# A change to a kernel

A Trainium2 kernel in Tile. Each change is traced through the code before it is run; then its result is given, and at the end why.

## The inputs

From the reference program:

~~~python
kernel_name = 'mk_prb_d2_jaxref_r8_9703f1'
~~~

The reference program's inputs, by name, type and shape:

~~~text
L0_attn_x: float32 [4, 256, 512]
L0_attn_Wq_d: float32 [512, 12]
L0_attn_bq_d: float32 [12]
L0_attn_W_qk: float32 [12, 128]
L0_attn_b_qk: float32 [128]
L0_attn_Wkv_d: float32 [512, 4]
L0_attn_bkv_d: float32 [4]
L0_attn_Wv_u: float32 [4, 512]
L0_attn_bv_u: float32 [512]
L0_attn_Wo: float32 [512, 512]
L0_attn_bo: float32 [512]
L0_ffn_W_gate: float16 [1792, 512]
L0_ffn_W_up: float16 [1792, 512]
L0_ffn_W_down: float16 [512, 1792]
L1_attn_in_proj_w: float32 [512, 2048]
L1_attn_conv_w: float32 [1024, 4]
L1_attn_conv_b: float32 [1024]
L1_attn_x_proj_w: float32 [64, 1024]
L1_attn_dt_proj_w: float32 [1024, 32]
L1_attn_dt_bias: float32 [1024]
L1_attn_A_log: float32 [1024, 16]
L1_attn_D_param: float32 [1024]
L1_attn_out_proj_w: float32 [512, 1024]
L1_attn_dt_ln_w: float32 [32]
L1_attn_B_ln_w: float32 [16]
L1_attn_C_ln_w: float32 [16]
L1_ffn_base_W: float32 [512, 512]
L1_ffn_router_W: float32 [8, 512]
L1_ffn_lora_A: float32 [8, 512, 16]
L1_ffn_lora_B: float32 [8, 16, 512]
~~~

## The kernel

This version passes the check below. Parts that the changes do not touch are left out, as marked.

~~~python
from contextlib import ExitStack
import concourse.bass as bass
import concourse.tile as tile
from concourse import mybir
from concourse._compat import with_exitstack
F16 = mybir.dt.float16
F32 = mybir.dt.float32
F32R = mybir.dt.float32r
AF = mybir.ActivationFunctionType
ALU = mybir.AluOpType
AX = mybir.AxisListType
PSUM = bass.MemoryType.PSUM
DRAM = bass.MemoryType.DRAM
P = 128
B, S, D = 4, 256, 512
T = B * S
NTB = T // P
HC = D // P
NH, KVL, QL = 32, 4, 12
M = 1792
MC = M // P
DIN, NST, KC, RK = 1024, 16, 4, 32
DC = DIN // P
NE, LR = 8, 16
NG = 4
NB = P // NG
LN_EPS = 1e-5
RMS_EPS = 1e-6
C_ID, C_REP, C_MK, C_MQ, C_REV, C_BLK, C_END = 0, 128, 256, 260, 264, 280, 344
V_CW, V_CB, V_DB, V_AL, V_D, V_END = 0, 4, 5, 6, 22, 23
# ... lines 31 to 55 left out
):
    nc = tc.nc
    mm = nc.tensor.matmul
    ctx.enter_context(tc.manual_schedule())
    keep = ctx.enter_context(tc.tile_pool(name="keep", bufs=1))
    x = keep.tile([P, NTB, D], F32, name="x")
    cst = keep.tile([P, C_END], F32, name="cst")
    def load_block(tb, eng):
        eng.dma_start(x[:, tb, :], x_d[tb * P : (tb + 1) * P, :])
# ... lines 65 to 71 left out
    eps = keep.tile([P, 3], F32, name="eps")
# ... lines 73 to 76 left out
    psmm = ctx.enter_context(tc.tile_pool(name="psmm", bufs=3, space=PSUM))
    ps0 = ExitStack()
    pssc = ps0.enter_context(tc.tile_pool(name="pssc", bufs=2, space=PSUM))
    psav = ps0.enter_context(tc.tile_pool(name="psav", bufs=1, space=PSUM))
    pre = ctx.enter_context(tc.tile_pool(name="pre", bufs=1, side="right"))
    att = ExitStack()
    ap1 = att.enter_context(tc.tile_pool(name="att", bufs=1, side="right"))
    wlat = ap1.tile([P, HC, 40], F32, name="wlat")
    nc.sync.dma_start(wlat[:, :, 0:32], wlat_d[:, :, 0:32])
    nc.sync.dma_start(wlat[:, :, 32:40], wlat_d[:, :, QL : QL + 8])
    wqk = ap1.tile([QL, 1 + 2 * P], F32, name="wqk")
    nc.sync.dma_start(wqk, wqk_d)
    blat = ap1.tile([P, 3], F32, name="blat")
    nc.sync.dma_start(blat, blat_d)
    mat = l0.enter_context(tc.tile_pool(name="mat", bufs=1))
    m_att = mat.tile([P, 2, D], F32, name="m_att")
    live = {}
    fold = ExitStack()
    make = fold.enter_context(tc.tile_pool(name="fold", bufs=1))
    bo = mat.tile([1, D + P], F32, name="bo")
    idh = ident.rearrange("p (g h r) -> p g h r", g=4, h=4)
    zq = make.tile([P, 4, 4 + P], F32, name="zq")
    nc.gpsimd.memset(zq, 0.0)
    zs = make.tile([40, P], F32, name="zs")
    nc.gpsimd.memset(zs, 0.0)
    zz = make.tile([40, S], F32, name="zz")
    nc.gpsimd.memset(zz, 0.0)
    selq = ap1.tile([P, 4, 4 + P], F32R, name="selq")
    selk = ap1.tile([40, P], F32R, name="selk")
    ks = ap1.tile([40, S], F32R, name="ks")
    mask = ap1.tile([P, 8], F32, name="mask")
    bhalf = ap1.tile([P, 2], F32, name="bhalf")
    zk = ap1.tile([P, NTB, 56], F32, name="zk")
    nc.gpsimd.memset(zk, 0.0)
    mpl2 = []
    for i in range(2):
        t = ap1.tile([P, 2, 4, 32], F32, name=f"mpl{i}")
# ... lines 114 to 134 left out
    def masks():
        nc.vector.tensor_reduce(
            mask, ident.rearrange("p (h r) -> p r h", h=4)[:, 16:24, :], AX.X, ALU.add
        )
        nc.vector.tensor_scalar_mul(mask, mask, -1.0)
        nc.vector.tensor_scalar_mul(bhalf, blat[:, 0:2], 1.0 / KVL**0.5)
    def fold_load():
        live["wvt"] = ffn.tile([P, 4, P], F32, tag="g", name="wvt", bufs=2)
        nc.sync.dma_start(live["wvt"], wvt_d)
        live["wo"] = ap1.tile([P, 4, D], F32, tag="pe", name="wo", bufs=2)
        nc.sync.dma_start(live["wo"], wo_d)
        nc.sync.dma_start(bo, bo_d)
    def fold_att(hf):
        wvt, wo = live["wvt"], live["wo"]
        pm = psmm.tile([P, D], F32, tag="mm", name="pm")
        for c in range(2):
            mm(pm, lhsT=wvt[:, 2 * hf + c, :], rhs=wo[:, 2 * hf + c, :],
               start=(c == 0), stop=(c == 1 and hf == 1))
        if hf == 0:
            mm(pm, lhsT=bo[:, D : D + P], rhs=bo[:, 0:D], start=False, stop=True)
        nc.scalar.copy(m_att[:, hf, :], pm)
    tok = {}
    def ln_begin(th):
        tok[th] = (
            ap1.tile([P, HC, 512], F32, tag="pe", name="xnT", bufs=2),
            tuple(ffn.tile([P, HC, 512], F32R, tag=f"x{n}", name=f"x{n}") for n in ("hi", "lo")),
            ap1.tile([P, 4, 2], F32, tag="ln_mv", name="mv"),
            ap1.tile([P, 4], F32, tag="ln_rs", name="rs"),
        )
    def ln_stats(th, i):
        mv = tok[th][2]
        st = ap1.tile([P, 6], F32, tag="ln_st", name="st", bufs=2)
        nc.vector.bn_stats(st, x[:, 4 * th + i, :])
        nc.vector.bn_aggr(mv[:, i, :], st)
    def ln_root(th, i, n):
        mv, rs = tok[th][2:]
        nc.scalar.activation(rs[:, i : i + n], mv[:, i : i + n, 1], AF.Sqrt, bias=eps[:, 0:1])
    def ln_scale(th, i, n):
        mv, rs = tok[th][2:]
        if th == 0 or i == 0:
            m = n if th == 0 else 4
            nc.vector.reciprocal(rs[:, i : i + m], rs[:, i : i + m])
        for k in range(i, i + n):
            xn = ap1.tile([P, D], F32, tag="ln_xn", name="xn", bufs=2)
            nc.vector.tensor_scalar(
                xn, x[:, 4 * th + k, :], mv[:, k, 0:1], rs[:, k : k + 1], ALU.subtract, ALU.mult
            )
            tok[th, k] = xn
    def ln_scale_act(th, i, n):
        mv, rs = tok[th][2:]
        sh = ap1.tile([P, 4], F32, tag="ln_sh", name="sh")
        nc.vector.scalar_tensor_tensor(
            sh[:, 0:n], mv[:, i : i + n, 0], -1.0, rs[:, i : i + n], ALU.mult, ALU.mult
        )
        for k in range(i, i + n):
            xn = ap1.tile([P, D], F32, tag="ln_xn", name="xn", bufs=2)
            nc.scalar.activation(xn, x[:, 4 * th + k, :], AF.Identity, bias=sh[:, k - i : k - i + 1],
                                 scale=rs[:, k : k + 1])
            tok[th, k] = xn
    def ln_turn(th, i):
        xnT, (hi, lo) = tok[th][:2]
        pt = psmm.tile([P, HC, P], F32, tag="mm", name="pt")
        for hc in range(HC):
            nc.tensor.transpose(pt[:, hc, :], tok[th, i][:, hc * P : (hc + 1) * P], ident)
        w = slice(i * P, (i + 1) * P)
        nc.scalar.copy(hi[:, :, w], pt)
        nc.scalar.copy(xnT[:, :, w], pt)
        tok[th, i] = pt
    def ln_rest(th, i):
        hi, lo = tok[th][1]
        w = slice(i * P, (i + 1) * P)
        nc.vector.tensor_tensor(lo[:, :, w], tok[th, i], hi[:, :, w].bitcast(F32), ALU.subtract)
    xns, first_ln = {}, {}
    def pre_stats(i):
        if i == 0:
            first_ln["mv"] = ap1.tile([P, 4, 2], F32, tag="ln_mv", name="mv")
            first_ln["rs"] = ap1.tile([P, 4], F32, tag="ln_rs", name="rs")
        st = ap1.tile([P, 6], F32, tag="ln_st", name="st", bufs=2)
        nc.vector.bn_stats(st, x[:, i, :])
        nc.vector.bn_aggr(first_ln["mv"][:, i, :], st)
    def pre_scale():
        mv, rs = first_ln["mv"], first_ln["rs"]
        nc.scalar.activation(rs[:, 0:2], mv[:, 0:2, 1], AF.Sqrt, bias=eps[:, 0:1])
        nc.vector.reciprocal(rs[:, 0:2], rs[:, 0:2])
        nc.vector.scalar_tensor_tensor(
            rs[:, 2:4], mv[:, 0:2, 0], -1.0, rs[:, 0:2], ALU.mult, ALU.mult
        )
        for i in range(2):
            first_ln[i] = ap1.tile([P, D], F32, tag="ln_xn", name="xn", bufs=2)
            nc.scalar.activation(first_ln[i], x[:, i, :], AF.Identity, bias=rs[:, 2 + i : 3 + i],
                                 scale=rs[:, i : i + 1])
        nc.scalar.preload_act_table_set("exp_and_others")
    def pre_turn(i):
        if i == 0:
            xns[0] = pre.tile([P, HC, S], F32, tag="xn1T", name="xn1T")
        pt = psmm.tile([P, HC, P], F32, tag="mm", name="pt")
        for hc in range(HC):
            nc.tensor.transpose(pt[:, hc, :], first_ln[i][:, hc * P : (hc + 1) * P], ident)
        nc.scalar.copy(xns[0][:, :, i * P : (i + 1) * P], pt)
    qs, kms = {}, {}
    def latents(b):
        xnT = tok[b // 2][0][:, :, b % 2 * S : (b % 2 + 1) * S]
        pl = psmm.tile([P, 2, S], F32, tag="mm", name="pl")
# ... lines 238 to 240 left out
        kT = ap1.tile([8, S], F32, tag="kT", name="kT")
        nc.scalar.activation(kT, pl[32:40, 0, :], AF.Identity, bias=blat[32:40, 2:3])
        nc.scalar.copy(ks[0:8, :], kT)
        cq = ap1.tile([P, 512], F32, tag="rd", name="cq")[:QL, 0:S]
# ... lines 245 to 248 left out
        kms[b] = ap1.tile([P, S], F32R, tag="km", name="km", bufs=2)
        p = psmm.tile([P, S], F32, tag="mm", name="pkm")
        mm(p, lhsT=selk, rhs=ks, start=True, stop=True)
        nc.scalar.copy(kms[b], p)
        yield
        pq = psmm.tile([P, 2, S], F32, tag="mm", name="pq")
        q8 = ap1.tile([P, 2, S], F32, tag="q8", name="q8")
# ... lines 256 to 258 left out
        for hf in range(2):
            nc.scalar.activation(q8[:, hf, :], pq[:, hf, :], AF.Identity,
                                 bias=bhalf[:, hf : hf + 1], scale=1.0 / KVL**0.5)
        part = [ap1.tile([P, 2, S], F32R, tag=f"q{n}", name=f"q{n}") for n in ("hi", "lo")]
        nc.scalar.copy(part[0], q8)
        yield
        nc.vector.tensor_tensor(part[1], q8, part[0].bitcast(F32), ALU.subtract)
        pz = psmm.tile([P, 2, P], F32, tag="mm", name="pz")
        for i in range(2):
            mm(pz[:, i, :], lhsT=kT[:, i * P : (i + 1) * P], rhs=ident[0:8, :], start=True, stop=True)
        nc.vector.tensor_copy(zk[:, 2 * b : 2 * b + 2, 24:32], pz[:, :, 0:8])
        yield
        qg = ap1.tile([P, 4, 2, S], F32R, tag="qg", name="qg", bufs=2)
        qs[b] = qg
        for gq in range(4):
            p = psmm.tile([P, 2, S], F32, tag="mm", name="pqg")
# ... lines 275 to 278 left out
            nc.scalar.copy(qg[:, gq], p)
            yield
    def rows(h):
        return slice(32 * h, 32 * h + 32)
    def scores_max(b, k, hp):
        gq, qb = k // 2, k % 2
        sc = pssc.tile([P, 2, 512], F32, tag="sc", name="sc")
        for hf in range(2):
            for i in range(2):
                w = rows(2 * hp + i)
                mm(sc[:, i, hf * S : (hf + 1) * S], lhsT=qs[b][w, gq, hf, qb * P : (qb + 1) * P],
                   rhs=kms[b][w], start=True, stop=True)
        nc.vector.tensor_reduce(
            mpl2[b % 2][:, qb, 2 * hp : 2 * hp + 2, 16 + 2 * gq : 18 + 2 * gq],
            sc.rearrange("p i (f k) -> p i f k", f=2), AX.X, ALU.max,
        )
    def put_max(b, gq):
        pm = psmm.tile([P, S], F32, tag="mm", name="pmT")
# ... lines 297 to 301 left out
        for hf in range(2):
            g = 2 * gq + hf
            q = qs[b][:, gq, hf, :]
            nc.vector.scalar_tensor_tensor(
                q, pm, mask[:, g : g + 1], q.bitcast(F32), ALU.mult, ALU.add
            )
    avs, pes = {}, {}
    def attend(b, k, t):
        c, h4 = k // 4, k % 4
        if t == 0:
            pes[b, k] = ap1.tile([P, 4, 512], F32, tag="pe", name="pe", bufs=2)
        sc = pssc.tile([P, 2, 512], F32, tag="sc", name="scT")
        for j in range(2):
            gq = 2 * t + j
            w = rows(gq ^ h4)
            mm(sc[:, j, :], lhsT=kms[b][w, c * P : (c + 1) * P], rhs=qs[b][w, gq],
               start=True, stop=True)
        nc.scalar.activation(pes[b, k][:, 2 * t : 2 * t + 2, :], sc, AF.Exp)
    def weigh(b, k):
        c, h4 = k // 4, k % 4
        if k == 0:
            avs[b] = psav.tile([P, 2, S], F32, tag="av", name="av")
        for gq in range(4):
            h = gq ^ h4
            mm(avs[b][32 * gq : 32 * gq + 32].rearrange("p a b -> p (a b)"),
               lhsT=zk[:, 2 * b + c, 24 - 8 * h : 56 - 8 * h], rhs=pes[b, k][:, gq, :],
               start=(c == 0 and h4 == 0), stop=(c == 1 and h4 == 3))
    def normalize(b):
        o8 = ffn.tile([P, 2, S], F32, tag="o8", name="o8")
        nc.scalar.copy(o8, avs[b])
        yield
        pd = psmm.tile([P, 2, S], F32, tag="mm", name="pden")
        mm(pd.rearrange("p a b -> p (a b)"), lhsT=rep, rhs=o8.rearrange("p a b -> p (a b)"),
           start=True, stop=True)
        rd = ffn.tile([P, 2, S], F32, tag="rd", name="rd")
        yield
        for i in range(4):
            w = slice(i * S // 4, (i + 1) * S // 4)
            nc.vector.reciprocal(rd[:, :, w], pd[:, :, w])
            nc.vector.tensor_tensor(
                o8ns[b // 2][:, :, b % 2 * S + i * S // 4 : b % 2 * S + (i + 1) * S // 4],
                o8[:, :, w], rd[:, :, w], ALU.mult,
            )
            yield
    o8ns, hids, wgus = {}, {}, {}
    NW = 2 * MC
    def load_w(i):
        if i < 2 * NW:
            t = ffn.tile([P, HC, P], F32R, tag="wgu", name="wgu", bufs=4)
            nc.gpsimd.dma_start(t, wgu_d[i % NW // 2, :, i % 2])
            wgus[i] = t
    def gate_up(th):
        hi, lo = hids[th]
        xs = tok[th][1]
        for m in range(MC):
            for k in range(2):
                i = th * NW + 2 * m + k
                load_w(i + 3)
                if th == 0 and k == 0 and m % 2 == 1:
                    nc.gpsimd.dma_start(wd[:, m - 1 : m + 1, :], wd_d[:, m - 1 : m + 1, :])
                ps = psmm.tile([P, 512], F32, tag="mm", name="pg" if k == 0 else "pu")
                for hc in range(HC):
# ... lines 364 to 366 left out
                    if hc < HC - 1:
                        yield
                if k == 0:
                    g = ffn.tile([P, 512], F32, tag="g", name="g", bufs=2)
                    nc.scalar.activation(g, ps, AF.Tanh, scale=0.5)
                    nc.vector.scalar_tensor_tensor(g, g, 1.0, ps, ALU.add, ALU.mult)
                else:
                    nc.vector.scalar_tensor_tensor(g, g, 0.5, ps, ALU.mult, ALU.mult)
                    nc.scalar.copy(hi[:, m, :], g)
                    nc.gpsimd.tensor_tensor(lo[:, m, :], g, hi[:, m, :].bitcast(F32), ALU.subtract)
                yield
    def down(th, i):
        tb = 4 * th + i
        po = psmm.tile([P, D], F32, tag="mm", name="po")
        for hf in range(2):
            mm(po, lhsT=o8ns[th][:, hf, i * P : (i + 1) * P], rhs=m_att[:, hf, :],
               start=(hf == 0), stop=False)
        yield
        for m in range(MC):
            for j in range(2):
                mm(po, lhsT=hids[th][j][:, m, i * P : (i + 1) * P], rhs=wd[:, m, :],
                   start=False, stop=(m == MC - 1 and j == 1))
            if m < MC - 1 or th:
                yield
        if tb < 5:
            nc.vector.tensor_tensor(x[:, tb, :], x[:, tb, :], po, ALU.add)
        else:
            live["last", tb] = po
        yield
    def add_last(tb):
        nc.vector.tensor_tensor(x[:, tb, :], x[:, tb, :], live.pop(("last", tb)), ALU.add)
    def go(gen, n=1000):
        for _ in range(n):
            if next(gen, 1) == 1:
                break
    def hidden(th):
        o8ns[th] = hid.tile([P, 2, 512], F32, tag="o8n", name="o8n")
        hids[th] = tuple(
            hid.tile([P, MC, 512], F32R, tag=f"h{n}", name=f"h{n}") for n in ("hi", "lo")
        )
    def attention(b, ff, after, step, side=()):
# ... lines 408 to 435 left out
    hid = l0.enter_context(tc.tile_pool(name="hid", bufs=1))
    ffs = ExitStack()
    ffn = ffs.enter_context(tc.tile_pool(name="ffn", bufs=1))
# ... lines 439 to 460 left out
    wd = hid.tile([P, MC, D], F32R, name="wd")
# ... lines 462 to 464 left out
    def maxima(b, pieces, second, side=()):
        side = dict(side)
        for k in range(8):
            for hp in range(2):
                scores_max(b, k, hp)
            for f, *args in side.get(k, ()):
                f(*args)
            go(ff, pieces[k])
            if k in (3, 5, 7):
                put_max(b, k // 2 - 1)
            go(second, 1)
        go(second)
# ... lines 477 to 482 left out
    attention(1, ff, False, 3, {
        0: [(next, norm), (ln_begin, 1)], 1: [(next, norm), (ln_stats, 1, 0)], 2: [(next, norm)],
        3: [(next, norm), (ln_stats, 1, 1)], 4: [(next, norm), (ln_stats, 1, 2)],
        5: [(next, norm), (ln_stats, 1, 3)], 7: [(ln_root, 1, 0, 4), (ln_scale, 1, 0, 2)],
    })
    go(ff, 1)
    weigh(1, 7)
    norm = normalize(1)
    next(norm)
    go(ff)
    ff = (0 for i in range(4) for _ in down(0, i))
    go(ff, 4)
    for n in (1, 2, 2):
        for _ in range(n):
            next(norm)
        go(ff, 3)
    for i in range(4):
# ... lines 500 to 517 left out
    norm = normalize(2)
    attention(3, ff, False, 5, {k: [(next, norm)] for k in range(6)})
    go(ff, 1)
    weigh(3, 7)
    att.close()
    we = ctx.enter_context(tc.tile_pool(name="we", bufs=1, side="right"))
    def weights(d, c0, eng=nc.sync):
        t = we.tile([P, 2, HC, P], F32, tag="w_in", name="w_in", bufs=3)
        eng.dma_start(t, d[:, c0 : c0 + 2])
        return t
    w_of = {("x", 0, 0): weights(inx_d, 0)}
    vec = we.tile([P, DC, V_END], F32, name="vec")
    nc.sync.dma_start(vec, vec_d)
    xpw = we.tile([P, DC, 64], F32, name="xpw")
    lnw = we.tile([64, 1], F32, name="lnw")
    dtw = we.tile([RK, DIN], F32, name="dtw")
    norm = normalize(3)
    next(norm)
    go(ff, 4)
    for _ in norm:
# ... lines 538 to 543 left out
    w1 = ctx.enter_context(tc.tile_pool(name="w1", bufs=1, side="right"))
    psx = ctx.enter_context(tc.tile_pool(name="psx", bufs=1, space=PSUM))
    psy = ctx.enter_context(tc.tile_pool(name="psy", bufs=1, space=PSUM))
    psb = ctx.enter_context(tc.tile_pool(name="psb", bufs=1, space=PSUM))
    scr = ctx.enter_context(tc.tile_pool(name="scr", bufs=4, space=DRAM))
    HALF = DC // 2
    NP = DC // 2
    NU = NST // NG
    PER = DC * NU
    xcs, nrms, dts, szs, crows = {}, {}, {}, {}, {}
    al = w1.tile([P, NG, DC, NST], F32, tag="u", name="al")
    def load_rest():
        for n in range(NG):
            for k in range(NG):
                nc.sync.dma_start(
                    al[n * NB : (n + 1) * NB, k],
                    vec_d[k * NB : (k + 1) * NB, :, V_AL : V_AL + NST],
                )
        nc.sync.dma_start(xpw, xp_d)
        nc.sync.dma_start(lnw, lnw_d)
        nc.sync.dma_start(dtw, dtw_d)
    aneg = w1.tile([P, DC, NG, NU], F32, name="aneg")
    stack = w1.tile([P, NB], F32, name="stack")
    bcsel = w1.tile([64, 2, NU, P], F32, name="bcsel")
    nc.vector.tensor_copy(
        bcsel.rearrange("p k g (n j) -> p (k g n) j", n=NG),
        ident[0:64, RK : RK + 2 * NST].unsqueeze(2).to_broadcast([64, 2 * NST, NB]),
    )
    nc.vector.tensor_reduce(stack, ident.rearrange("p (n j) -> p j n", n=NG), AX.X, ALU.add)
    dgs = w1.tile([P, DC, P], F32, name="dgs")
    pads = []
    for i in range(2):
        t = w1.tile([P, 2, KC - 1 + S], F32, name=f"pad{i}")
        nc.gpsimd.memset(t[:, :, 0 : KC - 1], 0.0)
        pads.append(t)
    decay = []
    made = {}
    early = mybir.DependencyInfo(mybir.DependencyClass.Sync, mybir.DependencyReason.DATA)
    def decay_tile(pool):
        t = pool.tile([P, NG, S], F32, name=f"decay{len(decay)}")
        nc.gpsimd.memset(t[:, :, 0:1], 0.0)
        decay.append(t)
    decay_tile(w1)
    ysum = psy.tile([P, S], F32, name="ysum")
    brow = [psb.tile([P, 2, S], F32, name=f"brow{i}") for i in range(2)]
    def odd(b):
        return act if b % 2 else w1
    def exp_set():
        nc.scalar.preload_act_table_set("natural_log_exp_and_others")
    def inv_root(out, v, e):
        nc.scalar.activation(out, v, AF.Ln, bias=e)
        nc.scalar.activation(out, out, AF.Exp, scale=-0.5)
    def norm_stats(b):
        mv = w1.tile([P, 2, 2], F32, tag="mv1", name="mv1", bufs=2)
        for i in range(2):
            st = w1.tile([P, 6], F32, tag="st1", name="st1", bufs=2)
            nc.vector.bn_stats(st, x[:, 2 * b + i, :])
            nc.vector.bn_aggr(mv[:, i, :], st)
        rs = w1.tile([P, 2], F32, tag="rsn", name="rsn", bufs=2)
        inv_root(rs, mv[:, :, 1], eps[:, 0:1])
        live["ln", b] = mv, rs
    def norm_scale(b):
        mv, rs = live["ln", b]
        sh = w1.tile([P, 2], F32, tag="sh1", name="sh1", bufs=2)
        nc.vector.scalar_tensor_tensor(sh, mv[:, :, 0], -1.0, rs, ALU.mult, ALU.mult)
        out = []
        for i in range(2):
            t = w1.tile([P, D], F32, tag="xnt", name="xnt", bufs=2)
            nc.scalar.activation(t, x[:, 2 * b + i, :], AF.Identity, bias=sh[:, i : i + 1],
                                 scale=rs[:, i : i + 1])
            out.append(t)
        live["xnt", b] = out
    def norm_turn(b, i):
        pt = psmm.tile([P, HC, P], F32, tag="mm", name="pt")
        for hc in range(HC):
            nc.tensor.transpose(pt[:, hc, :], live["xnt", b][i][:, hc * P : (hc + 1) * P], ident)
        live["pt", b, i] = pt
    act, late_w = None, {}
    def norm_copy(b, i):
        if i == 0:
            xns[b] = (act if b % 2 else pre).tile([P, HC, S], F32, tag="xn1T", name="xn1T")
        nc.scalar.copy(xns[b][:, :, i * P : (i + 1) * P], live["pt", b, i])
    def px_mm(b, p, i):
        if i == 0:
            live["px", b, p] = psmm.tile([P, 2, S], F32, tag="mm", name="px")
        w, px = w_of["x", b, p], live["px", b, p]
        for hc in range(HC):
            mm(px[:, i, :], lhsT=w[:, i, hc, :], rhs=xns[b][:, hc, :],
               start=(hc == 0), stop=(hc == HC - 1))
    both = ((1, 0), (1, 3), (2, 1), (2, 3), (3, 1), (3, 3))
    def conv_in(b, p):
        px = live["px", b, p]
        if p == 0:
            xcs[b] = (act if b % 3 else w1).tile([P, DC, S], F32, tag=f"xc{b % 3}", name="xc")
        nc.scalar.copy(pads[p % 2][:, :, KC - 1 :], px)
        v = [vec[:, 2 * p + i, :] for i in range(2)]
        if b:
            dg = live["dg"] = w1.tile([P, KC, P], F32, tag="dg", name="dg")
            for k in range(KC):
                nc.scalar.activation(dg[:, k, :], ident, AF.Identity, scale=v[0][:, V_CW + k : V_CW + k + 1])
        tp = live["tap"] = w1.tile([P, KC - 1, S], F32, tag="tap", name="tap")
        if (b, p) in both:
            tp = tp.rearrange("p k t -> p (k t)")
            for k in range(KC):
                nc.scalar.activation(tp[:, k * P : (k + 1) * P], ident, AF.Identity,
                                     scale=v[1][:, V_CW + k : V_CW + k + 1])
        else:
            nc.scalar.activation(xcs[b][:, 2 * p + 1, :], px[:, 1, :], AF.Identity,
                                 bias=v[1][:, V_CB : V_CB + 1], scale=v[1][:, V_CW + KC - 1 : V_CW + KC])
            for k in range(KC - 1):
                nc.scalar.activation(tp[:, k, :], pads[p % 2][:, 1, k : k + S], AF.Identity,
                                     scale=v[1][:, V_CW + k : V_CW + k + 1])
        if b == 0:
            nc.scalar.activation(px[:, 0, :], px[:, 0, :], AF.Identity, bias=v[0][:, V_CB : V_CB + 1],
                                 scale=v[0][:, V_CW + KC - 1 : V_CW + KC])
    def conv_taps(b, p):
        px, c = live["px", b, p], 2 * p
        if b == 0:
            for k in range(KC - 1):
                nc.vector.scalar_tensor_tensor(
                    px[:, 0, :] if k < KC - 2 else xcs[b][:, c, :], pads[p % 2][:, 0, k : k + S],
                    vec[:, c, V_CW + k : V_CW + k + 1], px[:, 0, :], ALU.mult, ALU.add,
                )
        else:
# ... lines 668 to 674 left out
        if (b, p) not in both:
            xc = xcs[b][:, c + 1, :]
            for k in range(KC - 1):
                nc.gpsimd.tensor_tensor(xc, xc, live["tap"][:, k, :], ALU.add)
    def conv_out(b, p):
        for i in range(1 + ((b, p) in both)):
            c = 2 * p + i
            nc.scalar.activation(xcs[b][:, c, :], live["px", b, p][:, i, :], AF.Identity,
                                 bias=vec[:, c, V_CB : V_CB + 1])
    def conv_silu(b, z=None):
        nc.scalar.activation(xcs[b], xcs[b], AF.Silu)
        if z is not None:
            gate_silu(*z)
        else:
            exp_set()
    def pp_mm(b, h):
        if h == 0:
            live["pp"] = psmm.tile([P, 2, S], F32, tag="mm", name="pp")
        for c in range(h * HALF, (h + 1) * HALF):
            mm(live["pp"][:64, 0, :], lhsT=xpw[:, c, :], rhs=xcs[b][:, c, :],
               start=(c == 0), stop=(c == DC - 1))
    def pp_square(b):
        pp = live["pp"]
        sq = w1.tile([64, S], F32, tag="sq", name="sq")
        nc.scalar.activation(sq, pp[:64, 0, :], AF.Square)
        mm(pp[:64, 1, :], lhsT=cst[:64, C_BLK : C_BLK + 64], rhs=sq, start=True, stop=True)
        live["rs"] = w1.tile([64, S], F32, tag="sq", name="rs1")
        inv_root(live["rs"], pp[:64, 1, :], eps[:64, 1:2])
    def pp_norm(b):
        rs = live["rs"]
        nrms[b] = w1.tile([64, S], F32, tag="nrm", name="nrm")
        nc.vector.scalar_tensor_tensor(
            nrms[b], live["pp"][:64, 0, :], lnw[:, 0:1], rs, ALU.mult, ALU.mult
        )
    def b_rows(b, i):
        for g in (2 * i, 2 * i + 1):
            mm(brow[i][:, g % 2, :], lhsT=bcsel[:, 0, g, :], rhs=nrms[b], start=True, stop=True)
    def c_rows(b, i):
        pc = psmm.tile([P, 2, S], F32, tag="mm", name="pcr")
        for j in range(2):
            mm(pc[:, j, :], lhsT=bcsel[:, 1, 2 * i + j, :], rhs=nrms[b], start=True, stop=True)
        if i == 0:
            crows[b] = odd(b).tile([P, NU, S], F32, tag="cr", name="cr")
        nc.scalar.copy(crows[b][:, 2 * i : 2 * i + 2, :], pc)
    def step_in(b, h, q, part=(0, 1)):
        if q == 0 and part[0] == 0:
            dts[b, h] = odd(h).tile([P, HALF, S], F32, tag="dt", name="dt")
            live["u"] = w1.tile([P, HALF, S], F32, tag="u", name="u")
        pd = psmm.tile([P, 2, S], F32, tag="mm", name="pdt")
# ... lines 724 to 727 left out
        for i in part:
            j = 2 * q + i
            db = vec[:, h * HALF + j, V_DB : V_DB + 1]
            nc.scalar.activation(live["u"][:, j, :], pd[:, i, :], AF.Abs, bias=db)
            nc.scalar.activation(dts[b, h][:, j, :], pd[:, i, :], AF.Relu, bias=db)
    def step_exp(b, h, q=slice(0, 4)):
        if q.start == 0:
            live["lw"] = w1.tile([P, HALF, S], F32, tag="lw", name="lw")
            live["e"] = w1.tile([P, HALF, S], F32, tag="e", name="e")
        u, w, e = (live[n][:, q, :] for n in ("u", "lw", "e"))
        nc.scalar.activation(u, u, AF.Exp, scale=-1.0)
        nc.scalar.activation(w, u, AF.Identity, bias=1.0)
        nc.scalar.activation(e, w, AF.Identity, bias=eps[:, 2:3])
        nc.scalar.activation(w, w, AF.Ln)
    def one_step(c):
        pd = psmm.tile([P, 2, S], F32, tag="mm", name="pdt")[:, 0, :]
        mm(pd, lhsT=dtw[:, c * P : (c + 1) * P], rhs=nrms[0][0:RK, :], start=True, stop=True)
        t = live["one"] = w1.tile([P, KC - 1, S], F32, tag="tap", name="one")
        u, w, e = (t[:, k, :] for k in range(3))
        db = vec[:, c, V_DB : V_DB + 1]
        nc.scalar.activation(u, pd, AF.Abs, bias=db)
        nc.scalar.activation(dts[0, 0][:, c, :], pd, AF.Relu, bias=db)
        nc.scalar.activation(u, u, AF.Exp, scale=-1.0)
        nc.scalar.activation(w, u, AF.Identity, bias=1.0)
        nc.scalar.activation(e, w, AF.Identity, bias=eps[:, 2:3])
        nc.scalar.activation(w, w, AF.Ln)
    def one_out(c):
        u, w, e = (live["one"][:, k, :] for k in range(3))
        dt = dts[0, 0][:, c, :]
        nc.gpsimd.tensor_tensor(e, u, e, ALU.subtract)
        nc.gpsimd.tensor_tensor(e, e, w, ALU.add)
        nc.gpsimd.tensor_tensor(dt, dt, e, ALU.add)
    def step_out(b, h, q, k):
        s = slice(2 * q, 2 * q + 2)
        e, dt = live["e"][:, s, :], dts[b, h][:, s, :]
        if k == 0:
            nc.gpsimd.tensor_tensor(e, live["u"][:, s, :], e, ALU.subtract)
        elif k == 1:
            nc.gpsimd.tensor_tensor(e, e, live["lw"][:, s, :], ALU.add)
        else:
            nc.gpsimd.tensor_tensor(dt, dt, e, ALU.add)
            send("dt", b, 2 * h + q, dt)
    def step_x(b, p):
        du = w1.tile([P, 2, S], F32, tag="xnt", name="du", bufs=2)
        q = 2 * (p % (NP // 2))
        nc.gpsimd.tensor_tensor(
            du, dts[b, p // (NP // 2)][:, q : q + 2, :], xcs[b][:, 2 * p : 2 * p + 2, :], ALU.mult
        )
        send("du", b, p, du)
    def send(n, b, p, t):
        live[n, b, p] = scr.tile([2, P, S], F32, tag=n, name=f"{n}d")
        nc.sync.dma_start(live[n, b, p].rearrange("c p t -> p c t"), t)
    def spread(n, b, c):
        t = w1.tile([P, NG, S], F32, tag=f"{n}s", name=f"{n}s", bufs=2)
        src = live[n, b, c // 2][c % 2].rearrange("(k j) t -> j k t", k=NG)
        made[n, b, c] = [nc.sync.dma_start(t[i * NB : (i + 1) * NB], src) for i in range(NG)]
        live[n + "s", b, c] = t
    def pz_mm(b, p, i):
        if i == 0:
            live["pz", b, p] = psmm.tile([P, 2, S], F32, tag="mm", name="pz1")
        w, pz = w_of["z", b, p], live["pz", b, p]
        for hc in range(HC):
            mm(pz[:, i, :], lhsT=w[:, i, hc, :], rhs=xns[b][:, hc, :],
               start=(hc == 0), stop=(hc == HC - 1))
    def gate_silu(b, *ps):
        for p in ps:
            szs[b, p] = act.tile([P, 2, S], F32, tag="sz", name="sz", bufs=3)
            nc.scalar.activation(szs[b, p], live["pz", b, p], AF.Silu)
        exp_set()
    lent = {"d": ("d", "w_in", "d", "w_in"), "h": ("w_in", "lw", "e", "u")}
    ahead = 3
    def lend(n, u):
        tag = lent[n][u]
        pool, bufs = (we, 3) if tag == "w_in" else (w1, 1)
        return pool.tile([P, NG, S], F32, tag=tag, name=n, bufs=bufs)
    def decays(u):
# ... lines 804 to 808 left out
        else:
            da = lend("d", u)
            nc.gpsimd.memset(da[:, :, 0:1], 0.0)
        live["da", u] = da
        for k in range(NG):
            made["da", u] = nc.scalar.activation(
                da[:, k, 1:], live["dts", b, c][:, k, 1:], AF.Exp, scale=aneg[:, c, k, g : g + 1]
            )
    def scan_in(u):
        b, c, g = u // PER, u % PER // NU, u % NU
        if u >= 8:
            i = nc.vector.engine_nop()
            first = made["du", b, c] if g == 0 else []
            for j in (*first, made["da", u], made["hc", u - 4], made["sum", u - 4]):
                tc.add_manual_dep(i.ins, j.ins.name, early, reason="the scan's waits")
        bx = psx.tile([P, NG, S], F32, tag="bx", name="bx")
        nc.vector.tensor_tensor(
            bx, brow[g // 2][:, g % 2, :].unsqueeze(1).to_broadcast([P, NG, S]), live["dus", b, c], ALU.mult
        )
        live["bx"] = bx
    def scan(u, parts=1):
        b, c, g = u // PER, u % PER // NU, u % NU
        da, bx = live.pop(("da", u)), live["bx"]
        if u < len(lent["h"]):
            h = lend("h", u)
        else:
            h = act.tile([P, NG, S], F32, tag="h", name="h", bufs=4)
        for k in range(parts):
            n = slice(k * NG // parts, (k + 1) * NG // parts)
            nc.vector.tensor_tensor_scan(
                h[:, n].rearrange("p n t -> p (n t)"), da[:, n].rearrange("p n t -> p (n t)"),
                bx[:, n].rearrange("p n t -> p (n t)"), 0.0, ALU.mult, ALU.add,
            )
            made["hc", u] = (nc.vector if k == NG - 1 else nc.gpsimd).tensor_tensor(
                h[:, n], h[:, n],
                crows[b][:, g, :].unsqueeze(1).to_broadcast([P, NG // parts, S]), ALU.mult,
            )
        live["hc", u] = h
    def states_sum(u):
        b, c, g = u // PER, u % PER // NU, u % NU
        hc = live.pop(("hc", u))
        if g == 0:
            mm(ysum, lhsT=dgs[:, c, :], rhs=xcs[b][:, c, :], start=True, stop=False)
        for k in range(NG):
            made["sum", u] = mm(ysum[k * NB : (k + 1) * NB, :], lhsT=stack, rhs=hc[:, k, :],
                                start=False, stop=(g == NU - 1))
    def take_sum(b, c):
        (nc.scalar.copy if b or c else nc.vector.tensor_copy)(xcs[b][:, c, :], ysum)
    def gate(b, c):
        nc.gpsimd.tensor_tensor(
            xcs[b][:, c, :], xcs[b][:, c, :], szs[b, c // 2][:, c % 2, :], ALU.mult
        )
    def router(b, i):
        if i == 0:
            live["ml"] = act.tile([P, NR, NE + P], F32, tag="ml", name="ml")
        pr = psmm.tile([P, NE + P], F32, tag="mm", name="pr")
        for hc in range(HC):
            mm(pr, lhsT=xns[b + i // 2][:, hc, i % 2 * P : (i % 2 + 1) * P], rhs=late_w["rl"][:, hc, :],
               start=(hc == 0), stop=(hc == HC - 1))
        nc.scalar.copy(live["ml"][:, i, :], pr)
    NR = 4
    m1 = w1.tile([P, NR], F32, name="m1")
    b2 = w1.tile([P, NR], F32, name="b2")
    ex = w1.tile([P, NR, NE], F32, name="ex")
    sel2 = w1.tile([P, NR, NE], F32, name="sel2")
    rev = cst[:, C_REV : C_REV + NE].unsqueeze(1).to_broadcast([P, NR, NE])
    def over(v):
        return v.unsqueeze(2).to_broadcast([P, NR, NE])
    def first_of(out, tmp, val, top):
        nc.vector.tensor_reduce(top, val, AX.X, ALU.max)
        nc.vector.tensor_tensor(tmp, val, over(top), ALU.is_equal)
        nc.vector.tensor_tensor(tmp, tmp, rev, ALU.mult)
        nc.vector.tensor_reduce(m1, tmp, AX.X, ALU.max)
        nc.vector.tensor_tensor(out, tmp, over(m1), ALU.is_equal)
    def route_exp(b):
        lg = live["ml"][:, :, 0:NE]
        nc.vector.tensor_reduce(m1, lg, AX.X, ALU.max)
        nc.vector.tensor_tensor(ex, lg, over(m1), ALU.subtract)
        nc.scalar.activation(ex, ex, AF.Exp)
    def route(b):
        w = psx.tile([P, NG, S], F32, tag="bx", name="w")
        m2 = w[:, 0, 0:NR]
        sel, best, tmp = (
            w[:, k, 0 : NR * NE].rearrange("p (i e) -> p i e", e=NE) for k in (1, 2, 3)
        )
        first_of(sel, sel, ex, m2)
        nc.vector.scalar_tensor_tensor(best, sel, -4.0, ex, ALU.mult, ALU.add)
        first_of(sel2, tmp, best, b2)
        nc.vector.tensor_tensor(sel, sel, sel2, ALU.add)
        nc.vector.tensor_tensor(sel, sel, ex, ALU.mult)
        nc.vector.tensor_tensor(m2, m2, b2, ALU.add)
        nc.vector.reciprocal(b2, m2)
        nc.vector.scalar_tensor_tensor(sel, sel, 2.0, over(b2), ALU.mult, ALU.mult)
        for n in range(2):
            mid = act.tile([P, 2, NE, LR], F32, tag="mid", name="mid", bufs=2)
            for i in (2 * n, 2 * n + 1):
                nc.vector.tensor_tensor(
                    mid[:, i % 2], live["ml"][:, i, NE:].rearrange("p (e r) -> p e r", r=LR),
                    sel[:, i, :].unsqueeze(2).to_broadcast([P, NE, LR]), ALU.mult,
                )
            live["mid", b + n] = mid
    def expert_turn(b):
        pt = psmm.tile([P, S], F32, tag="mm", name="pt1")
        for i in range(2):
            nc.tensor.transpose(
                pt[:, i * P : (i + 1) * P], live["mid", b][:, i].rearrange("p e r -> p (e r)"), ident
            )
        live["mt"] = act.tile([P, S], F32, tag="mt", name="mt")
        nc.scalar.copy(live["mt"], pt)
    def dense(b, i, k):
        if k == 0:
            live["po", b, i] = psmm.tile([P, D], F32, tag="mm", name="po1")
        for hc in (2 * k, 2 * k + 1):
            mm(live["po", b, i], lhsT=xns[b][:, hc, i * P : (i + 1) * P], rhs=late_w["bw"][:, hc, :],
               start=(hc == 0), stop=False)
    def expert_out(b, i):
        mm(live["po", b, i], lhsT=ident, rhs=x[:, 2 * b + i, :], start=False, stop=False)
        mm(live["po", b, i], lhsT=live["mt"][:, i * P : (i + 1) * P], rhs=late_w["lb"],
           start=False, stop=False)
    def out_mm(b, i, c):
        mm(live["po", b, i], lhsT=xcs[b][:, c, i * P : (i + 1) * P], rhs=late_w["ow"][:, c, :],
           start=False, stop=(c == DC - 1))
    def out_x(b, i, side=0):
        tb = 2 * b + i
        (nc.vector.tensor_copy if side else nc.scalar.copy)(x[:, tb, :], live.pop(("po", b, i)))
        (nc.scalar if side else nc.sync).dma_start(out_d[tb * P : (tb + 1) * P, :], x[:, tb, :])
    def load_x(b, p):
        w_of["x", b, p] = weights(inx_d, 2 * p)
    def load_z(b, p):
        w_of["z", b, p] = weights(inz_d, 2 * p)
# ... lines 939 to 941 left out
    for c in range(DC):
        nc.gpsimd.tensor_scalar(
            dgs[:, c, :], ident, vec[:, c, V_D : V_D + 1], 1.0, ALU.mult, ALU.mult
        )
    for p in range(NP):
# ... lines 947 to 957 left out
    for i in range(2):
        v = vec[:, 6 + i, :]
        nc.scalar.activation(px[:, i, :], px[:, i, :], AF.Identity, bias=v[:, V_CB : V_CB + 1],
                             scale=v[:, V_CW + KC - 1 : V_CW + KC])
    for i in range(2):
        for k in range(KC - 1):
            nc.vector.scalar_tensor_tensor(
                px[:, i, :] if k < KC - 2 else xcs[0][:, 6 + i, :], pads[1][:, i, k : k + S],
                vec[:, 6 + i, V_CW + k : V_CW + k + 1], px[:, i, :], ALU.mult, ALU.add,
            )
    nc.scalar.activation(xcs[0][:, 0:6, :], xcs[0][:, 0:6, :], AF.Silu)
    nc.scalar.activation(xcs[0][:, 6:8, :], xcs[0][:, 6:8, :], AF.Silu)
    exp_set()
    sel = w1.tile([P, KC - 1, S], F32, tag="tap", name="sel").rearrange("p k t -> p (k t)")
    nc.vector.tensor_copy(
        sel[:, 0 : NG * P].rearrange("p (k n j) -> p k n j", k=NG, n=NG),
        ident.rearrange("p (k j) -> p k j", k=NG).unsqueeze(2).to_broadcast([P, NG, NG, NB]),
    )
    for n in range(NG):
        w = slice(n * NB, (n + 1) * NB)
        nc.scalar.activation(
            aneg[w], al[w].rearrange("p k c (g n) -> p c k g n", n=NG)[:, :, :, :, n], AF.Exp
        )
    nc.gpsimd.tensor_scalar(aneg, aneg, -1.0, 1.0, ALU.mult, ALU.mult)
    go(ff, 8)
    pp_mm(0, 0)
# ... lines 984 to 987 left out
    for j in range(2):
        step_in(0, 0, 0, (j,))
        step_exp(0, 0, slice(j, j + 1))
    b_rows(0, 0)
    c_rows(0, 0)
    u, e, lw = live["u"], live["e"], live["lw"]
    dt = dts[0, 0]
    du = w1.tile([P, 2, S], F32, tag="xnt", name="du", bufs=2)
    for j, eng in ((0, nc.vector), (1, nc.gpsimd)):
        eng.tensor_tensor(e[:, j, :], u[:, j, :], e[:, j, :], ALU.subtract)
        eng.tensor_tensor(e[:, j, :], e[:, j, :], lw[:, j, :], ALU.add)
        eng.tensor_tensor(dt[:, j, :], dt[:, j, :], e[:, j, :], ALU.add)
        eng.tensor_tensor(du[:, j, :], dt[:, j, :], xcs[0][:, j, :], ALU.mult)
    go(ff, 5)
    pdts = psx.tile([P, NG, S], F32, tag="bx", name="pdts")
    for k in range(NG):
        mm(pdts[:, k, :], lhsT=sel[:, k * P : (k + 1) * P], rhs=dt[:, 0, :], start=True, stop=True)
    live["dts", 0, 0] = w1.tile([P, NG, S], F32, tag="dts", name="dts", bufs=2)
    live["dus", 0, 0] = w1.tile([P, NG, S], F32, tag="dus", name="dus", bufs=2)
    nc.vector.tensor_copy(live["dts", 0, 0], pdts)
    for i in range(2):
        pdu = psmm.tile([P, 2, S], F32, tag="mm", name="pdus")
        for k in range(2):
            mm(pdu[:, k, :], lhsT=sel[:, (2 * i + k) * P : (2 * i + k + 1) * P], rhs=du[:, 0, :],
               start=True, stop=True)
        nc.vector.tensor_copy(live["dus", 0, 0][:, 2 * i : 2 * i + 2, :], pdu)
    for n, t in (("dt", dt[:, 1, :]), ("du", du[:, 1, :])):
        live[n, 0, 0] = scr.tile([2, P, S], F32, tag=n, name=f"{n}d")
# ... lines 1016 to 1024 left out
    def open_act():
        nonlocal act
        l0.close()
        act = ctx.enter_context(tc.tile_pool(name="act", bufs=1))
        for _ in range(ahead):
            decay_tile(act)
        for n, shape, d in (("rl", [P, HC, NE + P], rl_d), ("bw", [P, HC, D], base_d),
                            ("lb", [P, D], lb_d), ("ow", [P, DC, D], ow_d)):
            late_w[n] = act.tile(shape, F32, name=n), d
    def load_late(n, k=0, of=1):
        t, d = late_w[n]
        w = slice(k * t.shape[1] // of, (k + 1) * t.shape[1] // of)
        nc.sync.dma_start(t[:, w], d[:, w])
        if k == of - 1:
            late_w[n] = t
    at, mid_at, late_at, end_at = {}, {}, {}, {}
    def put(b, s, f, *a):
        at.setdefault(b * PER + s, []).append((f, a))
    def put_mid(b, s, f, *a):
        mid_at.setdefault(b * PER + s, []).append((f, a))
    def put_end(b, s, f, *a):
        end_at.setdefault(b * PER + s, []).append((f, a))
    def put_late(b, s, f, *a):
        late_at.setdefault(b * PER + s, []).append((f, a))
    for b in range(B):
        nxt = b + 1
        if b:
# ... lines 1052 to 1055 left out
            put(b, 3, out_x, b - 1, 1)
            put(b, 4, dense, b - 1, 0, 0)
            put(b, 5, dense, b - 1, 0, 1)
            put(b, 5, expert_out, b - 1, 0)
            for c in range(DC):
                put(b, 6 + c if c < 2 or nxt == B else 14 + c, out_mm, b - 1, 0, c)
            put(b, 15 if nxt == B else 23, out_x, b - 1, 0)
        else:
            put(b, 1, one_out, 2)
            put(b, 1, one_step, 3)
            put(b, 2, one_out, 3)
            put_late(b, 2, load_z, b, 0)
            put_late(b, 2, lambda: send("dt", 0, 1, dts[0, 0][:, 2:4, :]))
            put_late(b, 2, step_x, b, 1)
            put(b, 4, load_z, b, 1)
            put(b, 9, load_late, "rl")
# ... lines 1072 to 1080 left out
            put(b, 12, gate_silu, b, 1)
            put_late(b, 1, add_last, 5)
            put_late(b, 3, add_last, 6)
            put_late(b, 4, add_last, 7)
        if b:
            put(b, 0, gate_silu, b, 0, 1)
        put(b, 1 if b else 5, step_in, b, 1, 0)
        put(b, 2 if b else 6, step_in, b, 1, 1)
        put(b, 3 if b else 7, step_exp, b, 1)
        for q, us in enumerate(((5, 6, 7), (10, 12, 14)) if b else ((9, 10, 11), (13, 15, 16))):
            for k in range(3):
                put(b, us[k], step_out, b, 1, q, k)
# ... lines 1093 to 1105 left out
        if nxt < B:
# ... lines 1107 to 1109 left out
            put(b, 3 if b else 5, norm_turn, nxt, 0)
            (put if b else put_late)(b, 4 if b else 5, norm_copy, nxt, 0)
            put(b, 4 if b else 5, norm_turn, nxt, 1)
            (put if b else put_late)(b, 5, norm_copy, nxt, 1)
            for p in range(NP):
                put(b, 2 * p if b else (5, 6, 9, 9)[p], load_x, nxt, p)
                for i in range(2):
                    put(b, 6 + o + 2 * p + i, px_mm, nxt, p, i)
                put(b, 8 + o + 2 * p, conv_in, nxt, p)
                put(b, 9 + o + 2 * p, conv_taps, nxt, p)
            put(b, 16 + o, conv_out, nxt, NP - 1)
            put(b, 16 + o, conv_silu, nxt, (b, 2))
            put_end(b, 17, pp_mm, nxt, 0)
            put(b, 18, pp_mm, nxt, 1)
            put(b, 19, pp_square, nxt)
            put_mid(b, 21, pp_norm, nxt)
            put_late(b, 21, step_in, nxt, 0, 0)
            put(b, 22, step_in, nxt, 0, 1)
            put(b, 22, c_rows, nxt, 0)
            if b % 2 == 0:
                put(b, 23, route_exp, b)
            put(b, 23, step_exp, nxt, 0, slice(0, 2))
            put(b, 23, step_exp, nxt, 0, slice(2, 4))
            put(b, 23, c_rows, nxt, 1)
            for q in range(2):
                for k in range(3):
                    put(b, 24 + 3 * q + k, step_out, nxt, 0, q, k)
            put(b, 27, step_x, nxt, 0)
            put(b, 27, spread, "dt", nxt, 0)
            put(b, 29, spread, "du", nxt, 0)
            put(b, 30, step_x, nxt, 1)
            put(b, 30, b_rows, nxt, 0)
            put(b, 31, spread, "dt", nxt, 1)
            put(b, 23, load_z, nxt, 0)
            put(b, 25, load_z, nxt, 1)
            for k, u in enumerate((27, 28, 29, 31)):
                put(b, u, pz_mm, nxt, k // 2, k % 2)
            if b % 2 == 0:
                for i, u in enumerate((16, 17, 19, 20)):
                    put(b, u, router, b, i)
                put(b, 25, route, b)
            put(b, 26, expert_turn, b)
            put(b, 25, dense, b, 1, 0)
            put(b, 26, dense, b, 1, 1)
            put(b, 28, expert_out, b, 1)
        else:
            put(b, 12, expert_turn, b)
            put(b, 17, dense, b, 0, 0)
            put(b, 18, dense, b, 0, 1)
            put(b, 18, expert_out, b, 0)
            put(b, 20, dense, b, 1, 0)
            put(b, 21, dense, b, 1, 1)
            put(b, 21, expert_out, b, 1)
    total = B * PER
    late, gated = [], []
    due = {}
    for v in range(5, total):
        due.setdefault(max(v - ahead + (v % PER == 0), 3), []).append(v)
    for u in range(total + 2):
        last = u - 2
        shut = (last // PER, last % PER // NU) if last >= 0 and last % NU == NU - 1 else None
        if shut and shut != (0, 0) and u < total:
            take_sum(*shut)
# ... lines 1173 to 1183 left out
        if u > total:
            b, c = shut
            for i in range(2):
                w = slice(i * P, (i + 1) * P)
                nc.vector.tensor_tensor(xcs[b][:, c, w], ysum[:, w], szs[b, c // 2][:, c % 2, w], ALU.mult)
        if u < total:
            scan(u, 1 if u < total - 1 else 4)
# ... lines 1191 to 1218 left out
def _layout(i):
    import numpy as np
    def f32(shape):
        return np.zeros(shape, np.float32)
    def chunked(w, n=P):
        return w.reshape(-1, n, w.shape[1]).transpose(1, 0, 2)
# ... lines 1225 to 1232 left out
    cst[:, C_REV : C_REV + 2 * NE] = np.tile(np.arange(NE, 0, -1), 2)[None, :]
# ... lines 1234 to 1263 left out
    )
    lora_a = i["L1_ffn_lora_A"].transpose(1, 0, 2).reshape(D, NE * LR)
    return {
        "x": i["L0_attn_x"].reshape(T, D),
# ... lines 1268 to 1286 left out
        "rl": chunked(np.concatenate([i["L1_ffn_router_W"].T, lora_a], axis=1)),
        "lb": i["L1_ffn_lora_B"].reshape(NE * LR, D),
    }
def kernel(**inputs):
# ... lines 1291 to 1296 left out
    for name, a in laid.items():
        a = np.ascontiguousarray(a)
        arrays[f"in_{name}"] = a
        args.append(
            nc.dram_tensor(f"in_{name}", a.shape, mybir.dt.from_np(a.dtype), kind="ExternalInput").ap()
        )
    args.append(nc.dram_tensor("out_0", (T, D), F32, kind="ExternalOutput").ap())
# ... lines 1304 to 1308 left out
~~~

## The check

Each version is built for the chip and then run in the instruction-level simulator with its race detector on. The run must end, and the outputs must be finite and agree with the reference within bounds. A version can fail by a data race, a semaphore race, a deadlock, NaN or inf, wrong values, a read of memory that it has not written, or a refusal by the build. The simulator fills memory that was never written with NaN and refuses most reads of bytes that still belong to an earlier tile. Tile gives a tile its slot at its first write; tiles of one tag take their slots in the order in which the code first writes them, while other ready work may be reordered; a deadlock over slots is found when the kernel is built. The race detector takes semaphore waits and drains, with what follows from them, as order. Queue order serves between TensorE's matmuls and transposes, except in the row-tile case below; on another engine it does not order a compute instruction's write after an earlier compute instruction's read, whatever the distance. It also counts as data races, when nothing orders them, two engines on one PSUM bank and 32-partition quadrant, reads included; two matmuls from different row tiles of one tiling mode into one bank and quadrant; and two Pool instructions in which different Q7 cores both read or both write the same 16 partitions, the cores being counted from each operand's start partition. A wait on an engine's compute instruction covers its earlier compute instructions. Most reads of SBUF or PSUM bytes last written under another tensor's name are refused, padding included.

## Change 1, to the kernel above

~~~diff
--- before.py
+++ after.py
@@ -867,46 +867,54 @@
                start=(hc == 0), stop=(hc == HC - 1))
         nc.scalar.copy(live["ml"][:, i, :], pr)
     NR = 4
-    m1 = w1.tile([P, NR], F32, name="m1")
-    b2 = w1.tile([P, NR], F32, name="b2")
-    ex = w1.tile([P, NR, NE], F32, name="ex")
-    sel2 = w1.tile([P, NR, NE], F32, name="sel2")
+    m1, b2, e2 = (w1.tile([P, NR], F32, name=n) for n in ("m1", "b2", "e2"))
+    dl, sel1, sel2 = (w1.tile([P, NR, NE], F32, name=n) for n in ("dl", "sel1", "sel2"))
     rev = cst[:, C_REV : C_REV + NE].unsqueeze(1).to_broadcast([P, NR, NE])
     def over(v):
         return v.unsqueeze(2).to_broadcast([P, NR, NE])
-    def first_of(out, tmp, val, top):
-        nc.vector.tensor_reduce(top, val, AX.X, ALU.max)
-        nc.vector.tensor_tensor(tmp, val, over(top), ALU.is_equal)
-        nc.vector.tensor_tensor(tmp, tmp, rev, ALU.mult)
-        nc.vector.tensor_reduce(m1, tmp, AX.X, ALU.max)
-        nc.vector.tensor_tensor(out, tmp, over(m1), ALU.is_equal)
-    def route_exp(b):
+    def route():
+        vec_ = nc.vector
         lg = live["ml"][:, :, 0:NE]
-        nc.vector.tensor_reduce(m1, lg, AX.X, ALU.max)
-        nc.vector.tensor_tensor(ex, lg, over(m1), ALU.subtract)
-        nc.scalar.activation(ex, ex, AF.Exp)
-    def route(b):
-        w = psx.tile([P, NG, S], F32, tag="bx", name="w")
-        m2 = w[:, 0, 0:NR]
-        sel, best, tmp = (
-            w[:, k, 0 : NR * NE].rearrange("p (i e) -> p i e", e=NE) for k in (1, 2, 3)
+        vec_.tensor_reduce(m1, lg, AX.X, ALU.max)
+        yield
+        vec_.tensor_tensor(dl, lg, over(m1), ALU.subtract)
+        yield
+        vec_.scalar_tensor_tensor(sel1, dl, 0.0, rev, ALU.is_equal, ALU.mult)
+        yield
+        vec_.tensor_reduce(m1, sel1, AX.X, ALU.max)
+        yield
+        vec_.tensor_tensor(sel1, sel1, over(m1), ALU.is_equal)
+        yield
+        vec_.scalar_tensor_tensor(dl, sel1, -3e38, dl, ALU.mult, ALU.add)
+        yield
+        vec_.tensor_reduce(b2, dl, AX.X, ALU.max)
+        nc.scalar.activation(e2, b2, AF.Exp)
+        nc.scalar.activation(m1, e2, AF.Identity, bias=1.0)
+        yield
+        vec_.tensor_tensor(sel2, dl, over(b2), ALU.is_equal)
+        yield
+        vec_.tensor_tensor(sel2, sel2, rev, ALU.mult)
+        yield
+        vec_.tensor_reduce(b2, sel2, AX.X, ALU.max)
+        yield
+        vec_.tensor_tensor(sel2, sel2, over(b2), ALU.is_equal)
+        yield
+        vec_.reciprocal(m1, m1)
+        yield
+        vec_.tensor_tensor(sel2, sel2, over(e2), ALU.mult)
+        yield
+        vec_.tensor_tensor(sel1, sel1, sel2, ALU.add)
+        yield
+        vec_.scalar_tensor_tensor(sel1, sel1, 2.0, over(m1), ALU.mult, ALU.mult)
+        yield
+    def expert_mid(b, n):
+        mid = act.tile([P, 2, NE, LR], F32, tag="mid", name="mid", bufs=2)
+        i = slice(2 * n, 2 * n + 2)
+        nc.gpsimd.tensor_tensor(
+            mid, live["ml"][:, i, NE:].rearrange("p i (e r) -> p i e r", r=LR),
+            sel1[:, i, :].unsqueeze(3).to_broadcast([P, 2, NE, LR]), ALU.mult,
         )
-        first_of(sel, sel, ex, m2)
-        nc.vector.scalar_tensor_tensor(best, sel, -4.0, ex, ALU.mult, ALU.add)
-        first_of(sel2, tmp, best, b2)
-        nc.vector.tensor_tensor(sel, sel, sel2, ALU.add)
-        nc.vector.tensor_tensor(sel, sel, ex, ALU.mult)
-        nc.vector.tensor_tensor(m2, m2, b2, ALU.add)
-        nc.vector.reciprocal(b2, m2)
-        nc.vector.scalar_tensor_tensor(sel, sel, 2.0, over(b2), ALU.mult, ALU.mult)
-        for n in range(2):
-            mid = act.tile([P, 2, NE, LR], F32, tag="mid", name="mid", bufs=2)
-            for i in (2 * n, 2 * n + 1):
-                nc.vector.tensor_tensor(
-                    mid[:, i % 2], live["ml"][:, i, NE:].rearrange("p (e r) -> p e r", r=LR),
-                    sel[:, i, :].unsqueeze(2).to_broadcast([P, NE, LR]), ALU.mult,
-                )
-            live["mid", b + n] = mid
+        live["mid", b + n] = mid
     def expert_turn(b):
         pt = psmm.tile([P, S], F32, tag="mm", name="pt1")
         for i in range(2):
@@ -1126,8 +1134,6 @@
             put_late(b, 21, step_in, nxt, 0, 0)
             put(b, 22, step_in, nxt, 0, 1)
             put(b, 22, c_rows, nxt, 0)
-            if b % 2 == 0:
-                put(b, 23, route_exp, b)
             put(b, 23, step_exp, nxt, 0, slice(0, 2))
             put(b, 23, step_exp, nxt, 0, slice(2, 4))
             put(b, 23, c_rows, nxt, 1)
@@ -1147,11 +1153,16 @@
             if b % 2 == 0:
                 for i, u in enumerate((16, 17, 19, 20)):
                     put(b, u, router, b, i)
-                put(b, 25, route, b)
-            put(b, 26, expert_turn, b)
-            put(b, 25, dense, b, 1, 0)
-            put(b, 26, dense, b, 1, 1)
-            put(b, 28, expert_out, b, 1)
+                choice = route()
+                for k in range(15):
+                    (put_late, put_mid)[k % 2](b, 21 + (k + 1) // 2, next, choice)
+                put_late(b, 28, expert_mid, b, 0)
+                put_late(b, 29, expert_mid, b, 1)
+            o = 4 if b % 2 == 0 else 0
+            put(b, 26 + o, expert_turn, b)
+            put(b, 25 + o, dense, b, 1, 0)
+            put(b, 26 + o, dense, b, 1, 1)
+            put(b, 28 + o - o // 4, expert_out, b, 1)
         else:
             put(b, 12, expert_turn, b)
             put(b, 17, dense, b, 0, 0)
~~~

### Trace

1. The hunks in order.
   - Tiles: `m1`, `b2` stay, `ex` goes, and `e2`, `dl`, `sel1`, `sel2` are `w1` tiles of their own, of 16 or 128 bytes a partition.
   - `first_of`, `route_exp` and `route(b)` go, and with them the `psx` tile `w` of tag `bx`. A generator `route()` replaces them.
   - `expert_mid(b, n)` is new. It runs on Pool and writes an `act` tile of tag `mid`, bufs=2.
   - `put(b, 23, route_exp, b)` goes.
   - For even b, fifteen `next` calls go into `put_late`/`put_mid`, followed by `expert_mid` at late 28 and late 29.
   - `expert_turn`, `dense(b,1,*)` and `expert_out(b,1)` move for even b. They use tag `mm` of `psmm`, tag `mt`, and `late_w`.

2. Does the generator get enough calls? The yields follow max, subtract, `sel1` key, max, equal, mask, `b2` max with the two ACT ops, equal, times rev, max, equal, reciprocal, times `e2`, add, and scale, which is 15. `for k in range(15)` therefore performs all of them, and the fifteenth call stops at the last yield, so no StopIteration arises. The slots are k=0 late 21, k=1 mid 22, k=2 late 22, k=7 mid 25, k=13 mid 28, k=14 late 28. The driver that walks the lists is left out in part. The kept pair `put_mid(b, 21, pp_norm, nxt)` and `put_late(b, 21, step_in, ...)`, which needs `nrms`, shows mid ahead of late. The order is 0 to 14, then `expert_mid(b, 0)`, which was appended after k=14 in late 28.

3. Who writes each operand first? `live["ml"]` is written by `router` at 16, 17, 19 and 20, before late 21. `dl` is written at k=1 and `sel1` at k=2. `b2` is written at k=6, and `e2` comes from it on ACT at the same k. `m1` is read by k=4, then rewritten by ACT at k=6 and inverted at k=11. These cross-engine pairs are tracked through tile accesses, and Tile emits their semaphores. `b2` is overwritten at k=9 after ACT's read, which is also a tracked dependency. All first writes precede their reads.

4. Are the values right? `dl` is logit minus maximum, so the top entries are exactly 0. The `rev` key picks the first of them. `sel1 * -3e38 + dl` is finite in fp32, and the next maximum is the second logit's difference. `e2 = exp(b2)` and `m1 = 1 + e2`. The weights are 2/(1+e2) and 2·e2/(1+e2). This matches the old ratio, in which the top exponential was 1.

5. Is `expert_mid` legal on Pool? `mid`, `ml` and `sel1` are all SBUF, and the Trainium skill's PSUM page bars Pool only from PSUM. The views are `[P,2,8,16]` on both inputs. The two `mid` tiles are those of b and b+1. For b=0 they are read by `expert_turn(0)` at 30 and `expert_turn(1)` at 32+26. The tiles for b=2 come at 64+28, after both readers, so the two slots suffice.

6. Does the assignment `o = 4 if b % 2 == 0 else 0` disturb the other uses of `o`? `o` is set in left-out lines. In the printed text, every use such as `put(b, 16 + o, ...)` precedes the new assignment within the same b. Whether it is set anew each b is not visible, so nothing rests on it.

7. The moved calls for b=0 are now: `dense(0,1,0)` at 29, `expert_turn(0)` and `dense(0,1,1)` at 30, and `expert_out(0,1)` at 28+4-1 = 31. `mt` is written at 30 and read at 31 and at step 5 of the next batch. The next `mt` write is at step 26 of that batch. That order holds.

8. How many `mm` slots are live around step 30? `psmm` has bufs=3 and every one of its tiles has tag `mm`. The loop `for k, u in enumerate((27, 28, 29, 31))` gives the following for nxt=1.
   - `pz_mm(1,0,0)` at 27 first writes `live["pz",1,0]`, the first slot.
   - `pz_mm(1,0,1)` at 28 fills its other half.
   - `pz_mm(1,1,0)` at 29 first writes `live["pz",1,1]`, the second slot.
   - `dense(0,1,0)` at 29 first writes `live["po",0,1]`, the third slot.
   - `expert_turn(0)` at 30 asks for `pt = psmm.tile([P, S], F32, tag="mm", name="pt1")`, a fourth tile.

9. Can any of the three be free by 30? Both `pz` tiles are read by `nc.scalar.activation(szs[b, p], live["pz", b, p], AF.Silu)` in `gate_silu`, placed by `if b: put(b, 0, gate_silu, b, 0, 1)`. That is step 0 of batch 1, u=32 in the same numbering. The second half of `pz(1,1)` is not written until `pz_mm(1,1,1)` at 31. `live["po",0,1]` is further written at 30 and 31, and is read by `out_x(0,1)` at step 3 of batch 1. No left-out line can shorten these lives, since the printed later accesses still touch the tiles.

10. Could reordering help? The kernel enters `manual_schedule()`, and tiles of one tag are first written in code order. `pt1` comes after both `pz` tiles and `po1`. Its transposes on TensorE wait for a slot. The earliest release needs ACT's `gate_silu` at 32, which is traced after `nc.scalar.copy(live["mt"], pt)` at 30. That copy needs `pt1` itself. The `po` route also fails, because `expert_out(0,1)` reads `live["mt"]`, which again needs `pt1`. The `pz(1,0)` reader sits behind the `mt` copy on ACT's in-order queue, and that copy cannot start. The cycle closes.

11. Did the old placement avoid this? There `dense` was at 25 and `expert_turn` at 26. That held `po` and `pt1`, and `pt1` was released by the `mt` copy before `pz(1,0)` at 27 and `pz(1,1)` at 29, so at most three were live. For odd b the offset is 0 and the old positions stay. The fault arises at b=0 and again at b=2.

12. Space: removing `w` from `psx` relieves tag `bx`, and the SBUF growth is under 200 bytes a partition. Neither competes with step 10 as a failure.

13. Weighing: the routing arithmetic, generator count and Pool operands hold. The fourth simultaneous `mm` tile at step 30 of batch 0 is met on every schedule that keeps the code's order, and it is found while slots are assigned during the build. The forecast is a deadlock over the three `psmm` slots.

Verdict before the run: it deadlocks (chance of passing: 4 in 100).

### Result

The version deadlocked.

~~~text
DeadlockException: Deadlock detected!
Tile pt1_3762 (needed by I-3763, InstMatmult from kernel.py::921) is waiting for a slot of tag 'mm' of pool 'psmm' (bufs=3); all of that tag's slots are held by po1_3732, pz1_3676, pz1_3727.
Tile dts_3885 (needed by I-3886, InstDMACopy from kernel.py::783) is waiting for a slot of tag 'dts' (without tag= or offset=, a tile's tag is its name) of pool 'w1' (bufs=2); all of that tag's slots are held by dts_3671, dts_3784.
If the tiles on a line above must be live at the same time, raise bufs= for their tag or give some of them another tag.
  line 1315, in kernel: with tile.TileContext(nc) as tc:
~~~

## Trying a fix

Steps 8 to 10 of the trace found this fault: pt1_3762 is the transpose tile of `expert_turn(0)` at step 30, and its three holders are po1_3732 from `dense(0,1,0)` and pz1_3676 and pz1_3727 from `pz_mm`. The dts_3885 line is likely a consequence. A repair has to let pt1 take and return the third slot before po1.

~~~diff
--- before.py
+++ after.py
@@ -1160,5 +1160,5 @@
                 put_late(b, 29, expert_mid, b, 1)
             o = 4 if b % 2 == 0 else 0
-            put(b, 26 + o, expert_turn, b)
+            put(b, 29 if o else 26, expert_turn, b)
             put(b, 25 + o, dense, b, 1, 0)
             put(b, 26 + o, dense, b, 1, 1)
~~~

At step 29 `expert_turn` now stands after `pz_mm(nxt,1,0)` and before `dense(b,1,0)`. pt1 takes the third slot, the `mt` copy returns it, and po1 follows. `mid` for b is written at late 28, so its transposes have their data, and odd b keeps its old order. The risks are an `mm` user in left-out lines, the unseen setting of `o`, and a fault of the new routing that the deadlock hid. They look smaller than the cure. Chance of passing: 85 in 100.

The patched version passed the check.

The run confirms the cure: with `expert_turn` at 29 for even b, ahead of `dense(b,1,0)`, slots suffice and the routing agrees with the reference in the simulator; the patched version was not run on a chip. Taking and returning pt1's slot before po1 is one repair, not the only one, as the try's "has to" says: a first write of the second `pz` tile placed after the `mt` copy would break this wait too. No order is added beyond the new place. Given up is the step between `expert_mid(b, 0)` at late 28 and the transposes. `o` in left-out lines stays unseen, and no other printed place needs mending.

## Why change 1 failed

The stated check decides it: a tile claims its slot at its first write, tiles of one tag in code order, and a wait over slots that cannot end is found at the build. With `bufs=3`, a fourth live `mm` tile is fatal when each release depends on that tile. Before the change, the copy that frees the tile of `expert_turn` at 26 stood in the code ahead of `pz_mm` at 27, and it waited for no later `mm` tile.

On a chip. The build stops while the instructions are being ordered, so no program exists and nothing reaches a chip.

The trace in hindsight. Steps 8 to 10 decided it, and they hold. Recounted: 15 yields for 15 calls, `expert_out` at 28+4-1 = 31, growth of 144 bytes in declared tile sizes. Step 2's mid-before-late order rests on left-out driver lines inferred from the `pp_norm` and `step_in` pair, and step 6 left the earlier setting of `o` open. The patched version keeps `route()`, `expert_mid` and the late assignment of `o`, and passes, so neither doubt hid a fault that the check finds. Step 11's repeat at b=2 was not seen by itself, since the build stopped at the first cycle; the patch moves both places.

To carry over. When a change moves the first write of a tile in a shared tag, list every tile of that tag live at the new place, with the step of its last access, and compare the count with `bufs`. If the count is larger, check whether every release waits for the blocked tile, for example through data made from it or because its own reader stands ahead of the releasing read on an in-order queue.
